# Six residual layers: ReLU and FP4 feed-forwards, latent and decayed attention

A Trainium2 kernel in raw Bass, and a series of changes to it. Each change is traced through the code, then its result is given.

The kernel keeps `k.x` for eight batches in SBUF and runs six layers over it, each engine following its own instruction stream and ordered against the others by counting semaphores. An attention layer walks the batches with `for_batches`, four groups of four heads per batch and ten units per group. In one step the tensor engine runs `natural` scores for the current group, `main` scores for the group two steps back and projections for the group two steps ahead, while ScalarE takes the exponentials, VectorE the row maxima and residuals, and GpSimd the tile sums or most of the decays. In the latent layer the sync queue copies projected queries from `k.qpair` into `k.stack`, which has its own heads for every group and is refilled once per batch. PSUM banks 6 and 7 are handed out alternately by `spare()` in the order that `jobs` gives, and `free` and `left` hold the counts the tensor engine awaits before it reuses one.

## The inputs

The reference program's inputs, by name, type and shape:

~~~text
L0_attn_x_bld: float32 [8, 512, 128]
L0_attn_Wq: float32 [128, 16, 64]
L0_attn_Wkv_down: float32 [128, 32]
L0_attn_Wk_up: float32 [32, 16, 64]
L0_attn_Wv_up: float32 [32, 16, 64]
L0_attn_Wout: float32 [16, 64, 128]
L0_ffn_W1: float32 [128, 512]
L0_ffn_b1: float32 [512]
L0_ffn_W2: float32 [512, 128]
L0_ffn_b2: float32 [128]
L1_attn_W_attn: float32 [128, 384]
L1_attn_W_proj: float32 [128, 128]
L1_ffn_w_gate: float32 [352, 128]
L1_ffn_w_up: float32 [352, 128]
L1_ffn_w_down: float32 [128, 352]
~~~

## The kernel

This version passes the check below. Parts that the changes do not touch are left out, as marked.

~~~python
from contextlib import ExitStack
import numpy as np
import concourse.bass as bass
from concourse import mybir
F32 = mybir.dt.float32
F32R = mybir.dt.float32r
BF16 = mybir.dt.bfloat16
U32 = mybir.dt.uint32
ALU = mybir.AluOpType
ACT = mybir.ActivationFunctionType
AX = mybir.AxisListType.X
P = 128
B, L, D = 8, 512, 128
T = L // P
INTER = 512
C1 = INTER // P
H = 16
G = 4
NG = H // G
LD, HD = 32, 64
HD2 = 8
FI = 352
FT = (FI + P - 1) // P
FR = FI - (FT - 1) * P
BLK = 16
EPS = 1e-5
NEG = -1e30
ROWS = 96
UNITS = 10
PCOL = (0, 512, 1024, 896)
PW = 1280
DECAYED = ((0, 384), (512, PW))
NAT_PIECES = (((0, 3, 0),), ((0, 0, 0), (0, 2, 128)), ((1, 3, 0),), ((1, 0, 0), (1, 2, 128)),
              ((0, 1, 0), (1, 1, 256)))
MAIN_PIECES = (((0, 0, 0),), ((1, 0, 0),), ((0, 1, 0), (0, 3, 384)), ((1, 1, 0), (1, 3, 384)),
               ((0, 2, 0), (1, 2, 256)))
MAGIC = 1.5 * 2.0 ** 22
SCALE_STEPS = 6
WCOLS = 2 * FT * P + FI
# ... lines 40 to 42 left out
    def __init__(self, scale, inv, mg):
        self.scale, self.inv, self.mg = scale, inv, mg
class Neighbours:
    def __init__(self, prev, cur, next):
        self.prev, self.cur, self.next = prev, cur, next
class LayerSems:
    def __init__(self, sem, i):
# ... lines 50 to 56 left out
        self.nT = sem(f"l{i}_nT")
        self.res = sem(f"l{i}_res")
class MlpSems(LayerSems):
    def __init__(self, sem, i):
        LayerSems.__init__(self, sem, i)
        self.hp = sem(f"l{i}_hp")
        self.h = sem(f"l{i}_h")
        self.xb = sem(f"l{i}_xb")
        self.y = sem(f"l{i}_y")
class AttentionSems(LayerSems):
    def __init__(self, sem, i):
        LayerSems.__init__(self, sem, i)
        self.q = sem(f"l{i}_q")
        self.qh = sem(f"l{i}_qh")
        self.ql = sem(f"l{i}_ql")
        self.nat = sem(f"l{i}_nat")
        self.mx = sem(f"l{i}_mx")
# ... lines 74 to 76 left out
        self.mr = sem(f"l{i}_mr")
        self.main = sem(f"l{i}_main")
        self.ex = sem(f"l{i}_ex")
        self.pv = sem(f"l{i}_pv")
# ... lines 81 to 84 left out
        self.bc = sem(f"l{i}_bc")
        self.yn = sem(f"l{i}_yn")
        self.out = sem(f"l{i}_out")
        self.kh = sem(f"l{i}_kh")
# ... lines 89 to 121 left out
FIRST = Neighbours(cur=True, prev=False, next=True)
MID = Neighbours(cur=True, prev=True, next=True)
LAST = Neighbours(cur=True, prev=True, next=False)
DRAIN = Neighbours(cur=False, prev=True, next=False)
def target(kind, b, par, g, lag):
    s = g - lag
    if 0 <= s < NG:
        return (b, par, s) if kind.cur else None
    if s < 0:
        return (b - 1, 1 - par, s + NG) if kind.prev else None
    return (b + 1, 1 - par, s - NG) if kind.next else None
def for_batches(eng, body):
    body(0, 0, FIRST)
    body(1, 1, MID)
    with eng.Fori(1, B // 2 - 1) as i:
        body(i * 2, 0, MID)
        body(i * 2 + 1, 1, MID)
    body(B - 2, 0, MID)
    body(B - 1, 1, LAST)
    body(B, 0, DRAIN)
def jobs(kind, g, u, latent):
    found = []
    if kind.next and (g, u) == (2, 0):
        found.append("turn")
    if kind.next and (g, u) == (3, 0) and latent:
        found.append("latent")
    if kind.next and (g, u) == (3, 1 if latent else UNITS - 1):
        found.append("values")
    if u == 2 and target(kind, 0, 0, g, 1):
        found.append("maxima")
    if u == (3 if g == 3 else 5) and target(kind, 0, 0, g, -2) and not latent:
        found.append("keys")
    if kind.prev and g == 3 and 4 <= u < 4 + NG:
        found.append("spread")
    if u == UNITS - 1 and target(kind, 0, 0, g, -2):
        found.append("queries")
    if kind.prev and (g, u) == (3, UNITS - 1):
        found.append("output")
    return found
def wait(eng, sem, count):
    if not (isinstance(count, int) and count <= 0):
        eng.wait_ge(sem, count)
def ln_raw(dve, k, s, b):
    if k.x_ready[s.layer] is not None:
        dve.wait_ge(k.x_ready[s.layer], b + 1)
    for t in range(T):
        last = dve.bn_stats(k.stats[:, t, :], k.x[:, b, t, :])
    last.then_inc(s.stat, 1)
def ln_moments(dve, k, s, b):
    dve.wait_ge(s.stat, b + 1)
    dve.memset(k.gate_dve[:, 0:1], 0.0)
    for t in range(T):
        last = dve.bn_aggr(k.mv[:, t, :], k.stats[:, t, :])
    last.then_inc(s.aggr, 1)
    dve.wait_ge(s.aggr, b + 1)
    dve.tensor_scalar(k.ve[:, :], k.mv[:, :, 1], EPS, None, ALU.add).then_inc(s.ve, 1)
def ln_stats(dve, k, s, b):
    ln_raw(dve, k, s, b)
    ln_moments(dve, k, s, b)
def ln_rstd(pool, k, s, b):
    pool.wait_ge(s.ve, b + 1)
    pool.tensor_tensor(k.rstd[:, :], k.ve[:, :], k.half_neg[:, :], ALU.pow).then_inc(s.rstd, 1)
def ln_apply(dve, k, s, b, free, tiles=range(T)):
    if tiles[0] == 0:
        dve.wait_ge(s.rstd, b + 1)
        wait(dve, free, b)
    for t in tiles:
        last = dve.tensor_scalar(k.nrm[:, t, :], k.x[:, b, t, :], k.mv[:, t, 0:1],
                                 k.rstd[:, t:t + 1], ALU.subtract, ALU.mult)
    if tiles[-1] == T - 1:
        last.then_inc(s.n, 1)
def ln_start(dve, k, s):
    ln_stats(dve, k, s, 0)
    ln_apply(dve, k, s, 0, s.tr)
def turn_tiles(pe, k, dst, src):
    for t in range(T):
        last = pe.transpose(dst[:, t * P:(t + 1) * P], src[:, t, :], k.ident[:, :])
    return last
def mlp_tensor(pe, k, s):
    def turn(b):
        pe.wait_ge(s.n, b + 1)
        wait(pe, s.nT, b)
        turn_tiles(pe, k, k.bank[4], k.nrm).then_inc(s.tr, 1)
    def body(b, more):
# ... lines 206 to 212 left out
        pe.wait_ge(s.h, b * C1 + C1)
        wait(pe, s.res, b)
        for t in range(T):
            for c in range(C1):
# ... lines 217 to 225 left out
    def turned(b):
        act.wait_ge(s.tr, b + 1)
        act.activation(k.nT[:, :], k.bank[4][:, :], ACT.Copy).then_inc(s.nT, 1)
    def body(b, more):
        for c in range(C1):
            act.wait_ge(s.hp, b * C1 + (c + 1))
            act.activation(k.hT[:, c, :], k.bank[c % 2][:, :], ACT.Relu,
                           bias=k.b1[:, c:c + 1]).then_inc(s.h, 1)
        if more:
            turned(b + 1)
# ... lines 236 to 240 left out
def mlp_vector(dve, k, s, aside=None):
    def body(b, more):
        if more:
            ln_stats(dve, k, s, b + 1)
            ln_apply(dve, k, s, b + 1, s.tr)
        dve.wait_ge(s.y, b + 1)
        dve.wait_ge(s.xb, b + 1)
        xs = k.x[:, b, :, :].rearrange("p t d -> p (t d)")
        dve.scalar_tensor_tensor(xs, k.bank[5][:, :], 0.5, xs, ALU.mult, ALU.add).then_inc(s.res, 1)
    body(0, True)
    if aside is not None:
        aside()
    with dve.Fori(1, B - 1) as b:
        body(b, True)
    body(B - 1, False)
def mlp_gpsimd(pool, k, s, aside=None):
    def body(b, more):
        if more:
            ln_rstd(pool, k, s, b + 1)
        pool.wait_ge(s.n, b + 1)
        pool.tensor_tensor(k.x[:, b, :, :], k.x[:, b, :, :],
                           k.b2[:, :].unsqueeze(1).to_broadcast([P, T, D]), ALU.add).then_inc(s.xb, 1)
    ln_rstd(pool, k, s, 0)
    if aside is not None:
        aside()
    body(0, True)
    with pool.Fori(1, B - 1) as b:
        body(b, True)
    body(B - 1, False)
def att_tensor(pe, k, s, latent):
# ... lines 271 to 274 left out
    def spare():
        i = turn_of[0]
        turn_of[0] = 1 - i
        for sem, count in free[i]:
            wait(pe, sem, count)
        return i, k.bank[6 + i]
    def queries(rows, g, j, c0, n):
        if latent:
            return k.stack[0:rows, G * g + j, c0:c0 + n]
        return k.qpair[0:rows, g, c0:c0 + n]
    def keys(rows, par, g, j, c0, n):
        if latent:
            return k.kst[0:rows, par, c0:c0 + n]
        return k.stack[0:rows, G * g + j, c0:c0 + n]
    def natural(b, par, g, u):
        n = 4 * UNITS * b + (UNITS * g + u)
        out = k.bank[u % 2]
        if u == 0:
# ... lines 293 to 296 left out
            else:
                pe.wait_ge(s.ql, NG * b + (g + 1))
                pe.wait_ge(s.kz, NG * b + (g + 1))
        wait(pe, s.mx, n - 1)
# ... lines 301 to 306 left out
    def maxima(b, par, g):
# ... lines 308 to 314 left out
        free[i] = [(s.mr, NG * b + (g + 1))]
    def main(b, par, g, u):
        n = 4 * UNITS * b + (UNITS * g + u)
        out = k.bank[2 + u % 2]
        if u == 0:
            if latent:
                pe.wait_ge(s.mst[g % 2], 32 * b + 16 * (g // 2 + 1))
            else:
                pe.wait_ge(s.mr, NG * b + (g + 1))
        wait(pe, s.ex, n - 1)
        for h, j, c in MAIN_PIECES[u % 5]:
            w = L - j * P
            head = 2 * (u // 5) + h
            pe.matmul(out[:, c:c + w], keys(key_rows, par, g, head, j * P, P),
                      queries(key_rows, g, head, j * P, w),
                      start=(h, j, c) == MAIN_PIECES[u % 5][0], stop=False)
        first, more = MAIN_PIECES[u % 5][0][2], len(MAIN_PIECES[u % 5])
        step = MAIN_PIECES[u % 5][-1][2] - first
        if more == 1:
            diagonal, mask = out[:, first:first + P], k.mask_k[:, :]
        else:
            diagonal = out[:, :].rearrange("p (n c) -> p n c", c=P)[:, first // P::step // P, :]
            mask = k.mask_k[:, :].unsqueeze(1).to_broadcast([P, 2, P])
        last = pe.matmul(diagonal, k.ident_b[:, :], mask, start=False, stop=True)
        last.then_inc(s.main, 1)
    def sums(b, par, g, j):
        if j == 0:
            if not latent:
                pe.wait_ge(s.ex, 4 * UNITS * b + UNITS * (g + 1))
            if g == 0:
                wait(pe, s.dsb, b)
        if latent and j == 1:
            pe.wait_ge(s.ps, 3 * NG * b + 3 * (g + 1))
        for h in range(G):
            if latent:
                c0, c1 = (0, P) if j == 0 else (P, L)
                src = k.probs[:, g % 2, h, 0:P] if j == 0 else k.psum[:, g % 2, h, :]
                start, stop = g == 0 and j == 0, g == NG - 1 and j == 1
            else:
                c0, c1 = j * P, L
                src = k.probs[:, g % 2, h, PCOL[j]:PCOL[j] + L - j * P]
                start, stop = g == 0 and j == 0, g == NG - 1 and j == T - 1
            last = pe.matmul(k.bank[5][h * 32:(h + 1) * 32, c0:c1], k.dsel[:, g, :], src,
                             start=start, stop=stop)
        if latent and j == 1:
            last.then_inc(s.den, 1)
        elif not latent and g == NG - 1 and j == T - 1:
            last.then_inc(s.den, 1)
    def values(b, par, g, j):
        if j == 0:
            wait(pe, s.yt, NG * b + g)
            if latent:
                pe.wait_ge(s.ex, 4 * UNITS * b + UNITS * (g + 1))
                pe.wait_ge(s.ln, b + 1)
            else:
# ... lines 370 to 383 left out
    def project(b, par, g, what):
        i, out = spare()
        pe.wait_ge(s.nT, b + 1)
        if latent:
            pe.matmul(out[:, :], k.wqk[:, g, :, :].rearrange("p c j -> p (c j)"), k.nT[:, :],
                      start=True, stop=True).then_inc(s.q, 1)
            free[i] = [(s.qh, NG * b + (g + 1)), (s.ql, NG * b + (g + 1))]
        else:
            w, done, hi, lo = ((k.wq5, s.q, s.qh, s.ql) if what == "queries" else
                               (k.wk5, s.pk, s.kh, s.kl))
            pe.matmul(out[0:ROWS, :], w[:, g, :, :].rearrange("p a c -> p (a c)"), k.nT[:, :],
                      start=True, stop=True).then_inc(done, 1)
            free[i] = [(hi, NG * b + (g + 1)), (lo, NG * b + (g + 1))]
    def turn(b):
        i, out = spare()
        pe.wait_ge(s.n, b + 1)
        turn_tiles(pe, k, out, k.nrm).then_inc(s.tr, 1)
        free[i] = [(s.nT, b + 1)]
    def latent_rows(b):
        i, out = spare()
        pe.wait_ge(s.nT, b + 1)
        pe.matmul(out[0:ROWS, :], k.wkv[:, :, :].rearrange("p a c -> p (a c)"), k.nT[:, :],
                  start=True, stop=True).then_inc(s.pk, 1)
        free[i] = [(s.kh, b + 1), (s.kl, b + 1)]
    def batch_values(b):
        i, out = spare()
        pe.wait_ge(s.nT, b + 1)
        w = LD if latent else D
        for t in range(T):
            last = pe.matmul(out[:, t * w:(t + 1) * w], k.nT[:, t * P:(t + 1) * P],
                             k.wkv[:, 0, :] if latent else k.wv5[:, :], start=True, stop=True)
        last.then_inc(s.vp, 1)
        free[i] = [(s.ln if latent else s.v, b + 1)]
    def spread(b, g):
        i, out = spare()
        if g == 0:
            pe.wait_ge(s.rd, NG * b + NG)
        pe.matmul(out[:, :], k.bsel[:, g, :], k.rden[:, :], start=True, stop=True)\
          .then_inc(s.bc, 1)
        free[i] = [(s.yn, NG * b + (g + 1))]
    def output(b, par):
        i, out = spare()
        pe.wait_ge(s.yn, NG * b + NG)
        for t in range(T):
            for g in range(NG):
                last = pe.matmul(out[:, t * P:(t + 1) * P], k.yT[:, par, g, t * P:(t + 1) * P],
                                 (k.wvo if latent else k.wp5)[:, g, :],
                                 start=(g == 0), stop=(g == NG - 1))
        last.then_inc(s.out, 1)
        free[i] = [(s.res, b + 1)]
    def body(b, par, kind):
        if kind is FIRST:
            left = [(s.ql, 2)] if latent else [(s.ql, 2), (s.kl, 2)]
        elif isinstance(b, int) and b == 1:
            left = [(s.mr, NG - 1), (s.ql, NG + 2)] if latent else [(s.v, 2), (s.ql, NG + 2)]
        else:
            left = [(s.yn, NG * b - NG) if not kind.cur else (s.ql, NG * b + 2),
                    (s.res, b - 1)]
        free[0], free[1], turn_of[0] = left, left, 0
        for g in range(NG):
            lag = [target(kind, b, par, g, n) for n in range(5)]
            ahead = target(kind, b, par, g, -2)
            for u in range(UNITS):
                if lag[0]:
                    natural(*lag[0], u)
                if lag[2]:
                    main(*lag[2], u)
                for job in jobs(kind, g, u, latent):
                    if job == "turn":
                        turn(b + 1)
                    elif job == "latent":
                        latent_rows(b + 1)
                    elif job == "values":
                        batch_values(b + 1)
                    elif job == "maxima":
                        maxima(*lag[1])
                    elif job == "spread":
                        spread(b - 1, u - 4)
                    elif job == "output":
                        output(b - 1, 1 - par)
                    else:
                        project(*ahead, job)
                if u % 2 == 1 and u < 2 * T:
                    if lag[3] and not latent:
                        sums(*lag[3], u // 2)
                    if lag[pv_lag]:
                        values(*lag[pv_lag], u // 2)
                if latent and u == UNITS - 2 and lag[3]:
                    sums(*lag[3], 0)
                    sums(*lag[3], 1)
    turn(0)
    if latent:
        latent_rows(0)
    batch_values(0)
    for g in (0, 1):
        for job in ("queries",) if latent else ("queries", "keys"):
            project(0, 0, g, job)
    for_batches(pe, body)
def att_scalar(act, k, s, latent):
    pv_lag = 3 if latent else 4
    turn_of = [0]
    def spare():
        i = turn_of[0]
        turn_of[0] = 1 - i
        return k.bank[6 + i]
    def maxima(b, par, g):
        bank = spare()
        act.wait_ge(s.mt, NG * b + (g + 1))
        if latent:
            wait(act, s.mst[g % 2], 32 * b + 16 * (g // 2))
            act.activation(k.mrow[:, g % 2, :], bank[0:2 * G, :], ACT.Copy).then_inc(s.mr, 1)
        else:
            act.activation(k.qpair[ROWS:ROWS + 2 * G, g, :], bank[ROWS:ROWS + 2 * G, :], ACT.Copy)\
               .then_inc(s.mr, 1)
    def exps(b, par, g, u):
        n = 4 * UNITS * b + (UNITS * g + u)
        if u == 0 and latent:
            wait(act, s.ps, 3 * NG * b + 3 * (g - 1))
        elif u == 0:
            wait(act, s.dc, NG * b + (g - 1))
            wait(act, s.dd, NG * b + (g - 1))
        act.wait_ge(s.main, n + 1)
        src = k.bank[2 + u % 2]
        h, j, _ = MAIN_PIECES[u % 5][0]
# ... lines 508 to 514 left out
    def project(b, par, g, what):
        bank = spare()
        if latent:
            act.wait_ge(s.q, NG * b + (g + 1))
            wait(act, s.qst[g % 2], 96 * b + 48 * (g // 2))
            act.activation(k.qpair[:, 2 * (g % 2), :], bank[:, :], ACT.Copy).then_inc(s.qh, 1)
        elif what == "queries":
            act.wait_ge(s.q, NG * b + (g + 1))
            act.activation(k.qpair[0:ROWS, g, :], bank[0:ROWS, :], ACT.Copy).then_inc(s.qh, 1)
        else:
            act.wait_ge(s.pk, NG * b + (g + 1))
            wait(act, s.kz, NG * b + (g - 1))
            act.activation(k.kst[0:ROWS, g % 2, :], bank[0:ROWS, :], ACT.Copy).then_inc(s.kh, 1)
    def turned(b):
        bank = spare()
        act.wait_ge(s.tr, b + 1)
        act.activation(k.nT[:, :], bank[:, :], ACT.Copy).then_inc(s.nT, 1)
    def latent_rows(b, par):
        bank = spare()
        act.wait_ge(s.pk, b + 1)
        act.activation(k.kst[0:ROWS, par, :], bank[0:ROWS, :], ACT.Copy).then_inc(s.kh, 1)
# ... lines 536 to 544 left out
    def body(b, par, kind):
        turn_of[0] = 0
        for g in range(NG):
            lag = [target(kind, b, par, g, n) for n in range(5)]
            ahead = target(kind, b, par, g, -2)
            for u in range(UNITS):
                if lag[2]:
                    exps(*lag[2], u)
                for job in jobs(kind, g, u, latent):
                    if job == "turn":
# ... lines 555 to 559 left out
                    elif job == "maxima":
                        maxima(*lag[1])
                    elif job in ("queries", "keys"):
                        project(*ahead, job)
                    else:
                        spare()
                if u == UNITS - 2 and lag[pv_lag]:
                    pb, pp, pg = lag[pv_lag]
                    act.wait_ge(s.pv, NG * pb + (pg + 1))
                    act.activation(k.yT[:, pp, pg, :], k.bank[4][:, :], ACT.Copy).then_inc(s.yt, 1)
# ... lines 570 to 581 left out
def att_vector(dve, k, s, latent):
    turn_of = [0]
    def spare():
        i = turn_of[0]
        turn_of[0] = 1 - i
        return k.bank[6 + i]
# ... lines 588 to 599 left out
    def split_top(b, par, g):
        dve.wait_ge(s.mx, 4 * UNITS * b + UNITS * (g + 1))
        wait(dve, s.mt, NG * b + g)
        hi, lo = k.mm[:, :, ROWS:ROWS + G], k.mm[:, :, ROWS + G:ROWS + 2 * G]
        dve.tensor_copy(hi.bitcast(F32R), k.nmax[:, g % 2, :, :]).then_inc(s.hi, 1)
        dve.wait_ge(s.hi, NG * b + (g + 1))
        dve.tensor_tensor(lo, k.nmax[:, g % 2, :, :], hi, ALU.subtract).then_inc(s.nm, 1)
    def project(b, par, g, what):
        bank = spare()
        if latent:
            dve.wait_ge(s.qh, NG * b + (g + 1))
            wait(dve, s.qst[g % 2], 96 * b + 48 * (g // 2))
            c = 2 * (g % 2)
            dve.tensor_tensor(k.qpair[:, c + 1, :], bank[:, :], k.qpair[:, c, :].bitcast(F32),
                              ALU.subtract).then_inc(s.ql, 1)
        elif what == "queries":
            dve.wait_ge(s.qh, NG * b + (g + 1))
            lo = k.qpair[32:64, g, :]
            dve.tensor_tensor(lo, bank[32:64, :], lo.bitcast(F32), ALU.subtract).then_inc(s.ql, 1)
        else:
            dve.wait_ge(s.kh, NG * b + (g + 1))
            lo = k.kst[64:96, g % 2, :]
            dve.tensor_tensor(lo, bank[64:96, :], lo.bitcast(F32), ALU.subtract).then_inc(s.kl, 1)
    def latent_rows(b, par):
        bank = spare()
        dve.wait_ge(s.kh, b + 1)
        lo = k.kst[64:96, par, :]
        dve.tensor_tensor(lo, bank[64:96, :], lo.bitcast(F32), ALU.subtract).then_inc(s.kl, 1)
    def inverse(b, n):
        c = n * P
        if n == 0:
            dve.wait_ge(s.dsb, b + 1)
            wait(dve, s.bc, NG * b)
        dve.reciprocal(k.rden[:, c:c + P], k.den_sb[:, c:c + P]).then_inc(s.rd, 1)
    def normalise(b, par, g):
        bank = spare()
        dve.wait_ge(s.bc, NG * b + (g + 1))
        dve.wait_ge(s.yt, NG * b + (g + 1))
        y = k.yT[:, par, g, :]
        dve.tensor_tensor(y, y, bank[:, :], ALU.mult).then_inc(s.yn, 1)
    def residual(b):
        bank = spare()
        dve.wait_ge(s.out, b + 1)
        xs = k.x[:, b, :, :].rearrange("p t d -> p (t d)")
        dve.tensor_tensor(xs, bank[:, :], xs, ALU.add).then_inc(s.res, 1)
    def body(b, par, kind):
        def follow(g, u):
            for job in jobs(kind, g, u, latent):
# ... lines 648 to 651 left out
                elif job == "output":
                    residual(b - 1)
                elif job in ("queries", "keys"):
                    project(*target(kind, b, par, g, -2), job)
                else:
                    spare()
        turn_of[0] = 0
        for g in range(NG):
            dec = None if latent else target(kind, b, par, g, 3)
            for u in range(UNITS):
                if kind.cur:
                    top(b, par, g, u)
                if u > 0:
                    follow(g, u - 1)
                if g == 3 and kind.prev and u < NG:
                    inverse(b - 1, u)
                if dec and u in (4, 7):
                    decay(dve, k, s, dec, G - 1, G, s.dd, (DECAYED[u == 7],))
                if g == 0 and kind.next and u == 3:
                    ln_raw(dve, k, s, b + 1)
                if g == 0 and kind.next and u == 6:
                    ln_moments(dve, k, s, b + 1)
                if g == 1 and kind.next and u in (3, 6):
                    ln_apply(dve, k, s, b + 1, s.tr, (0, 1) if u == 3 else (2, 3))
            if kind.cur:
                split_top(b, par, g)
            follow(g, UNITS - 1)
    spare()
    if latent:
        latent_rows(0, 0)
    spare()
    for g in (0, 1):
        for job in ("queries",) if latent else ("queries", "keys"):
            project(0, 0, g, job)
    for_batches(dve, body)
def decay(eng, k, s, at, h0, h1, done, pieces):
    b, par, g = at
    if pieces[0] == DECAYED[0]:
        eng.wait_ge(s.ex, 4 * UNITS * b + UNITS * (g + 1))
        wait(eng, s.pv, NG * b + (g - 1))
    for h in range(h0, h1):
# ... lines 693 to 697 left out
def att_gpsimd(pool, k, s, latent):
    def mask_keys(b, par, g):
        if isinstance(b, int) and b == 0:
            pool.wait_ge(k.hmade, 1)
        pool.wait_ge(s.kl, NG * b + (g + 1))
        wait(pool, s.main, 4 * UNITS * b - 4 * UNITS + UNITS * (g + 1))
        pool.tensor_tensor(k.gate_pool[:, g:g + 1], k.half_neg[:, 0:1], k.half_neg[:, 1:2],
                           ALU.mult)
        for j in range(G):
            last = pool.tensor_scalar(k.stack[0:ROWS, G * g + j, :],
                                      k.kst[0:ROWS, g % 2, :].bitcast(F32),
                                      k.hmask[0:ROWS, j:j + 1], 1.0, ALU.mult, ALU.mult)
        last.then_inc(s.kz, 1)
    def sum_tiles(b, par, g):
        n = 3 * NG * b + 3 * g
        p, out = k.probs[:, g % 2, :, :], k.psum[:, g % 2, :, :]
        pool.wait_ge(s.ex, 4 * UNITS * b + UNITS * (g + 1))
        wait(pool, s.den, NG * b + (g - 1))
        pool.tensor_tensor(out, p[:, :, P:L], p[:, :, PCOL[1]:PCOL[1] + 3 * P], ALU.add)\
            .then_inc(s.ps, 1)
        pool.wait_ge(s.ps, n + 1)
        pool.tensor_tensor(out[:, :, P:], out[:, :, P:], p[:, :, PCOL[2]:PCOL[2] + 2 * P], ALU.add)\
            .then_inc(s.ps, 1)
        pool.wait_ge(s.ps, n + 2)
        pool.tensor_tensor(out[:, :, 2 * P:], out[:, :, 2 * P:], p[:, :, PCOL[3]:PCOL[3] + P],
                           ALU.add).then_inc(s.ps, 1)
    def body(b, par, kind):
        for g in range(NG):
            if g == 1 and kind.next:
                ln_rstd(pool, k, s, b + 1)
            if latent:
                at = target(kind, b, par, g, 3)
                if at:
                    sum_tiles(*at)
            else:
                dec = target(kind, b, par, g, 3)
                if dec:
                    decay(pool, k, s, dec, 0, G - 1, s.dc, DECAYED)
                ahead = target(kind, b, par, g, -2)
                if ahead:
                    mask_keys(*ahead)
    ln_rstd(pool, k, s, 0)
    if not latent:
        mask_keys(0, 0, 0)
        mask_keys(0, 0, 1)
    for_batches(pool, body)
def att_sync(sp, k, s):
    def project(b, par, g):
        c, heads = 2 * (g % 2), slice(G * g, G * g + G)
        sp.wait_ge(s.qh, NG * b + (g + 1))
        for r in (0, 64):
            sp.dma_start(k.stack[r:r + LD, heads, :].bitcast(F32), k.qpair[:, c, :].bitcast(F32))\
              .then_inc(s.qst[g % 2], 16)
        sp.wait_ge(s.ql, NG * b + (g + 1))
        sp.dma_start(k.stack[32:64, heads, :].bitcast(F32), k.qpair[:, c + 1, :].bitcast(F32))\
          .then_inc(s.qst[g % 2], 16)
    def body(b, par, kind):
        for g in range(NG):
            rows = target(kind, b, par, g, 1)
            if rows:
                rb, _, rg = rows
                sp.wait_ge(s.mr, NG * rb + (rg + 1))
                sp.dma_start(k.stack[ROWS:ROWS + 2, G * rg:G * rg + G, :].bitcast(F32),
                             k.mrow[:, rg % 2, :].bitcast(F32)).then_inc(s.mst[rg % 2], 16)
            ahead = target(kind, b, par, g, -2)
            if ahead:
                project(*ahead)
    project(0, 0, 0)
    project(0, 0, 1)
    for_batches(sp, body)
def unit_of(b, pair, more):
    return 3 * b + 1 + (0 if pair == 0 else 2 if more else 1)
def fp4_tensor(pe, k, s):
    def turn(b, unit):
        pe.wait_ge(s.pq, 3 * unit + 3)
        wait(pe, s.nT, b)
        turn_tiles(pe, k, k.bank[7], k.xq).then_inc(s.tr, 1)
    def gate_up(b, t):
        if t % 2 == 0:
            wait(pe, s.hm, 2 * b + t // 2)
        for i in range(2):
            last = pe.matmul(k.bank[2 * (t % 2) + i][:, 0:FI], k.nT[:, t * P:(t + 1) * P],
                             k.wgu[:, i, :], start=True, stop=True)
        last.then_inc(s.gu, 1)
    def down(b, pair, more, between=None):
        pe.wait_ge(s.pq, 3 * unit_of(b, pair, more) + 3)
        for t in range(2):
# ... lines 785 to 788 left out
            last.then_inc(s.ht, 1)
        if between is not None:
            between()
        for t in range(2):
            n = 2 * pair + t
            pe.wait_ge(s.hT, T * b + (n + 1))
            if n == 0:
                wait(pe, s.res, b)
            for c in range(FT):
                w = P if c < FT - 1 else FR
# ... lines 799 to 801 left out
    def body(b, more, first=False):
        pe.wait_ge(s.nT, b + 1)
        for t in (0, 1):
            gate_up(b, t)
        if not first:
            down(b - 1, 1, True)
        for t in (2, 3):
            gate_up(b, t)
        down(b, 0, more)
        if more:
            turn(b + 1, 3 * b + 2)
# ... lines 813 to 818 left out
def fp4_scalar(act, k, s):
    def turned(b):
        act.wait_ge(s.tr, b + 1)
        act.activation(k.nT[:, :], k.bank[7][:, :], ACT.Copy).then_inc(s.nT, 1)
    def gate(b, t):
        act.wait_ge(s.gu, T * b + (t + 1))
        if t % 2 == 0:
            wait(act, s.hm, 2 * b + t // 2)
        act.activation(k.sg[:, t % 2, :], k.bank[2 * (t % 2)][:, 0:FI], ACT.Silu).then_inc(s.sg, 1)
    def copy_h(b, t):
        bank = k.bank[4 + t % 2]
        act.wait_ge(s.ht, T * b + (t + 1))
        wait(act, s.dn, T * b + (t - 1))
        act.activation(k.hqT[0:FR, t % 2, FT - 1, :], bank[0:FR, (FT - 1) * P:FT * P], ACT.Copy)
        act.activation(k.hqT[:, t % 2, 0:FT - 1, :].rearrange("p c t -> p (c t)"),
                       bank[:, 0:(FT - 1) * P], ACT.Copy).then_inc(s.hT, 1)
    def body(b, more, first=False):
        for t in (0, 1):
            gate(b, t)
        if not first:
            for t in (2, 3):
                copy_h(b - 1, t)
# ... lines 841 to 853 left out
def fp4_vector(dve, k, s):
# ... lines 855 to 880 left out
    def norm(b, unit, before):
        dve.wait_ge(s.n, b + 1)
        wait(dve, s.pq, 3 * (before + 1))
        quantise(unit, k.nrm[:, :, :].rearrange("p t (n c) -> p (t n) c", c=BLK), k.xn,
                 k.xquant)
    def residual(b):
        dve.wait_ge(s.dn, T * b + T)
        xs = k.x[:, b, :, :].rearrange("p t d -> p (t d)")
        dve.scalar_tensor_tensor(xs, k.bank[6][:, :], 0.5, xs, ALU.mult, ALU.add).then_inc(s.res, 1)
    def body(b, more, first=False):
        if more:
# ... lines 892 to 905 left out
def fp4_gpsimd(pool, k, s):
    def round_to_grid(unit, xn, q, out):
        n = 3 * unit
        nb = xn.shape[1]
        pool.wait_ge(s.dq, SCALE_STEPS * unit + SCALE_STEPS)
        pool.tensor_tensor(xn, xn, q.mg, ALU.add).then_inc(s.pq, 1)
        pool.wait_ge(s.pq, n + 1)
        pool.tensor_tensor(xn, xn, q.mg, ALU.subtract).then_inc(s.pq, 1)
        pool.wait_ge(s.pq, n + 2)
        pool.tensor_tensor(out, xn, q.scale.unsqueeze(2).to_broadcast([P, nb, BLK]), ALU.mult)\
            .then_inc(s.pq, 1)
    def tiles(b, pair, more):
        h = k.h[:, pair, :, :].rearrange("p t (n c) -> p (t n) c", c=BLK)
        round_to_grid(unit_of(b, pair, more), h, k.hquant[pair], h)
    def norm(b, unit):
        wait(pool, s.tr, b)
        round_to_grid(unit, k.xn, k.xquant,
                      k.xq[:, :, :].rearrange("p t (n c) -> p (t n) c", c=BLK))
    def body(b, more):
        if more:
            ln_rstd(pool, k, s, b + 1)
        tiles(b, 0, more)
        if more:
            norm(b + 1, 3 * b + 2)
        tiles(b, 1, more)
    ln_rstd(pool, k, s, 0)
    norm(0, 0)
    body(0, True)
    with pool.Fori(1, B - 1) as b:
        body(b, True)
    body(B - 1, False)
def build(nc, a, layers=6):
    ctx = ExitStack()
    with ctx:
        k = Buffers()
        def sb(name, shape, dt=F32):
            return ctx.enter_context(nc.sbuf_tensor(name, shape, dt))
        def sem(name):
            return ctx.enter_context(nc.semaphore(name))
        k.bank = [ctx.enter_context(nc.psum_tensor(f"bank{i}", [P, 512], F32)) for i in range(8)]
# ... lines 946 to 1008 left out
        def quant_buffers(n):
            nb = n // BLK
            return Quant(scale=cut(nb), inv=cut(nb), mg=cut(n).rearrange("p (n c) -> p n c", c=BLK))
# ... lines 1012 to 1027 left out
        S = [kinds[i](sem, i) for i in range(layers)]
        k.x_ready = [None] + [s.res for s in S[:-1]]
        ld_x0, ld_x, ld_mlp, ld_att, ld_w4, ld_l4 = (
            sem(n) for n in ("ld_x0", "ld_x", "ld_mlp", "ld_att", "ld_w4", "ld_l4"))
# ... lines 1032 to 1039 left out
        @block.sync
        def _(sp):
            def load(dst, src, done):
                sp.dma_start(dst, src).then_inc(done, 16)
            load(k.x[:, 0, :, :], x_dram[0], ld_x0)
            load(k.w1[:, :], a["L0_ffn_W1"], ld_mlp)
            sp.dma_start(k.b1[:, :], a["L0_ffn_b1"].rearrange("(c p) -> p c", p=P),
                         allow_slow_non_contiguous=True).then_inc(ld_mlp, 16)
            load(k.w2[:, :, :], a["L0_ffn_W2"].rearrange("(c p) n -> p c n", p=P), ld_mlp)
# ... lines 1049 to 1057 left out
            for i in range(3):
                load(k.wkv[:, i, :], a["L0_attn_Wkv_down"], ld_att)
            sp.wait_ge(zeroed, 1)
            gate = w4[:, 0:FT * P].rearrange("p (c n) -> p c n", c=FT)
            up = w4[:, FT * P:2 * FT * P].rearrange("p (c n) -> p c n", c=FT)
# ... lines 1063 to 1072 left out
            if layers > 1:
                att_sync(sp, k, S[1])
            if layers > 4:
                sp.wait_ge(made, 2)
                for g in range(NG):
                    sp.dma_start(k.stack[ROWS:ROWS + 2 * G, G * g:G * g + G, :].bitcast(F32),
                                 pat[0:2 * G, :, :]).then_inc(placed, 16)
            for b in range(B):
                sp.wait_ge(S[-1].res, b + 1)
                sp.dma_start(out_dram[b], k.x[:, b, :, :]).then_inc(stored, 16)
            sp.wait_ge(stored, 16 * B)
        @block.gpsimd
        def _(pool):
# ... lines 1086 to 1100 left out
                               base=0, pattern=[[-1, P]], channel_multiplier=1).then_inc(made, 1)
            def selectors():
                pool.affine_select(out=k.ident_b[:, :], in_=k.ident_b[:, :], compare_op=ALU.not_equal,
                                   fill=1.0, base=0, pattern=[[-1, P]], channel_multiplier=1)\
                    .then_inc(picked, 1)
                last = k.mask_q[:, L - P:]
                pool.affine_select(out=last, in_=last, compare_op=ALU.is_ge,
                                   fill=NEG, base=0, pattern=[[-1, P]], channel_multiplier=1)\
                    .then_inc(picked, 1)
                pool.affine_select(out=k.mask_k[:, :], in_=k.mask_k[:, :], compare_op=ALU.is_ge,
                                   fill=NEG, base=0, pattern=[[1, P]], channel_multiplier=-1)\
                    .then_inc(picked, 1)
                sel = k.bsel[:, :, :].rearrange("p g (h c) -> p g h c", h=G)
                pool.affine_select(out=sel, in_=sel, compare_op=ALU.not_equal, fill=1.0, base=0,
                                   pattern=[[-1, NG], [-32, G], [0, LD]], channel_multiplier=1)\
                    .then_inc(picked, 1)
                for g in range(NG):
                    pool.memset(k.dsel[:, g, g:g + 1], 1.0).then_inc(picked, 1)
                pool.memset(k.dsel[:, :, G:], 1.0).then_inc(picked, 1)
                pool.affine_select(out=hm4, in_=hm4, compare_op=ALU.is_ge, fill=0.0, base=0,
                                   pattern=[[-32, 4], [-HD2, G]], channel_multiplier=1)\
                    .then_inc(by_pool, 1)
                pool.wait_ge(by_pool, 1)
                pool.affine_select(out=hm4, in_=hm4, compare_op=ALU.is_ge, fill=0.0, base=HD2 - 1,
                                   pattern=[[32, 4], [HD2, G]], channel_multiplier=-1)\
                    .then_inc(by_pool, 1)
                pool.wait_ge(ld_mlp, 64)
                pool.tensor_scalar(k.b2[:, :], k.b2[:, :], 0.5, 1.0, ALU.mult, ALU.mult)\
                    .then_inc(by_pool, 1)
                pool.wait_ge(by_pool, 3)
            mlp_gpsimd(pool, k, S[0], selectors)
            if layers > 1:
                att_gpsimd(pool, k, S[1], True)
            if layers > 2:
                pool.wait_ge(S[1].res, B)
                pool.memset(pat[0:2 * G, :, :], 0.0).then_inc(by_pool, 1)
                for half in range(2):
                    pool.wait_ge(by_pool, 4 + half)
                    done = by_pool if half == 0 else made
                    pool.affine_select(out=pat[0:2 * G, :, :], in_=pat[0:2 * G, :, :],
                                       compare_op=ALU.not_equal, fill=1.0, base=-G * half,
                                       pattern=[[-1, G], [0, L]], channel_multiplier=1).then_inc(done, 1)
                mlp_gpsimd(pool, k, S[2])
            if layers > 3:
                fp4_gpsimd(pool, k, S[3])
            if layers > 4:
                pool.wait_ge(S[3].res, B)
                pool.memset(k.pdec[:, :, :, 384:512], 0.0).then_inc(by_pool, 1)
                att_gpsimd(pool, k, S[4], False)
            if layers > 5:
                pool.wait_ge(S[4].res, B)
                fp4_gpsimd(pool, k, S[5])
        @block.scalar
        def _(act):
            act.wait_ge(ld_mlp, 64)
            mlp_scalar(act, k, S[0])
            if layers > 1:
                act.wait_ge(pe_w, 1)
                for i in range(2):
                    act.activation(wqT[:, 4 * i:4 * i + 4, :].rearrange("p n d -> p (n d)"),
                                   k.bank[i][:, :], ACT.Copy)
                act.wait_ge(pe_w, 2)
                act.activation(wkT.rearrange("p n c -> p (n c)"), k.bank[2][:, 0:256], ACT.Copy)
                act.activation(wvT.rearrange("p n c -> p (n c)"), k.bank[2][:, 256:512], ACT.Copy)\
                   .then_inc(act_w, 1)
                act.wait_ge(ld_l4, 16 * (3 + H))
                for i in range(3):
                    act.activation(k.wq5[:, :, i, :], wattn[:, 0:D].rearrange("p (g c) -> p g c", g=NG),
                                   ACT.Copy, scale=float(HD2) ** -0.5)
                    act.activation(k.wk5[:, :, i, :],
                                   wattn[:, D:2 * D].rearrange("p (g c) -> p g c", g=NG), ACT.Copy)
                act.wait_ge(pe_w, 3)
                for g in range(NG):
                    for odd in range(2):
                        act.activation(k.wqk[:, g, :, :].rearrange("p c (n o) -> p o n c", o=2)[:, odd],
                                       k.bank[3 - 2 * odd][:, g * 2 * LD:(g + 1) * 2 * LD]
                                       .rearrange("p (n c) -> p n c", n=2),
# ... lines 1178 to 1198 left out
            def link(ins):
                links[0] += 1
                ins.then_inc(dve_w, 1)
                dve.wait_ge(dve_w, links[0])
# ... lines 1203 to 1248 left out
        def _(pe):
# ... lines 1250 to 1252 left out
            if layers > 1:
                pe.wait_ge(S[0].res, B)
                pe.wait_ge(ld_att, 16 * 8)
                pe.wait_ge(picked, 5 + NG)
# ... lines 1257 to 1278 left out
            if layers > 2:
                pe.wait_ge(S[1].res, B)
                mlp_tensor(pe, k, S[2])
            if layers > 3:
                pe.wait_ge(S[2].res, B)
                pe.wait_ge(w4q, 1)
                for i in range(2):
# ... lines 1286 to 1296 left out
            if layers > 4:
                pe.wait_ge(S[3].res, B)
                pe.wait_ge(placed, 64)
                att_tensor(pe, k, S[4], False)
            if layers > 5:
                pe.wait_ge(S[4].res, B)
                fp4_tensor(pe, k, S[5])
_INS = ['L0_attn_x_bld', 'L0_attn_Wq', 'L0_attn_Wkv_down', 'L0_attn_Wk_up', 'L0_attn_Wv_up',
        'L0_attn_Wout', 'L0_ffn_W1', 'L0_ffn_b1', 'L0_ffn_W2', 'L0_ffn_b2', 'L1_attn_W_attn',
        'L1_attn_W_proj', 'L1_ffn_w_gate', 'L1_ffn_w_up', 'L1_ffn_w_down']
def kernel(**inputs):
# ... lines 1308 to 1312 left out
    for name in _INS:
        arr = _np.ascontiguousarray(inputs[name])
        arrays[f"in_{name}"] = arr
        aps[name] = nc.dram_tensor(f"in_{name}", arr.shape, F32, kind="ExternalInput").ap()
    arrays["in_decay"] = decay_table()
    aps["decay"] = nc.dram_tensor("in_decay", (P, PW), F32, kind="ExternalInput").ap()
    aps["out"] = nc.dram_tensor("out_x", (B, L, D), F32, kind="ExternalOutput").ap()
# ... lines 1320 to 1323 left out
~~~

## The check

Each version is built for the chip and then run in the instruction-level simulator with its race detector on. The run must end, and the outputs must be finite and agree with the reference within bounds. A version can fail by a data race (a PSUM bank conflict among them), a semaphore race, a deadlock, NaN or inf, wrong values, a read of memory that it has not written, or a refusal by the build. The simulator fills memory that was never written with NaN and refuses most reads of bytes that still belong to an earlier tile.

## Change 1, to the kernel above

~~~diff
--- before.py
+++ after.py
@@ -149,11 +149,11 @@
         found.append("values")
     if u == 2 and target(kind, 0, 0, g, 1):
         found.append("maxima")
-    if u == (3 if g == 3 else 5) and target(kind, 0, 0, g, -2) and not latent:
-        found.append("keys")
+    if u == (3 if g == 3 else 5) and target(kind, 0, 0, g, -2):
+        found.append("queries" if latent else "keys")
     if kind.prev and g == 3 and 4 <= u < 4 + NG:
         found.append("spread")
-    if u == UNITS - 1 and target(kind, 0, 0, g, -2):
+    if u == UNITS - 1 and target(kind, 0, 0, g, -2) and not latent:
         found.append("queries")
     if kind.prev and (g, u) == (3, UNITS - 1):
         found.append("output")
@@ -437,7 +437,7 @@
         elif isinstance(b, int) and b == 1:
             left = [(s.mr, NG - 1), (s.ql, NG + 2)] if latent else [(s.v, 2), (s.ql, NG + 2)]
         else:
-            left = [(s.yn, NG * b - NG) if not kind.cur else (s.ql, NG * b + 2),
+            left = [(s.yn, NG * b - NG) if latent or not kind.cur else (s.ql, NG * b + 2),
                     (s.res, b - 1)]
         free[0], free[1], turn_of[0] = left, left, 0
         for g in range(NG):
@@ -744,6 +744,7 @@
 def att_sync(sp, k, s):
     def project(b, par, g):
         c, heads = 2 * (g % 2), slice(G * g, G * g + G)
+        wait(sp, s.main, 4 * UNITS * b - 4 * UNITS + UNITS * (g + 1))
         sp.wait_ge(s.qh, NG * b + (g + 1))
         for r in (0, 64):
             sp.dma_start(k.stack[r:r + LD, heads, :].bitcast(F32), k.qpair[:, c, :].bitcast(F32))\
~~~

The latent layer's query projection moves from the last unit of a group to unit 3 or 5, its carried-over bank waits switch from `s.ql` to `s.yn`, and `att_sync` gains a wait on `s.main`. Two things are to be checked: whether every `main` reading `k.stack` finishes before `att_sync.project` overwrites it, and whether `left` covers the last readers of both spare banks.

In the latent layer `main` reads its queries from `k.stack[0:rows, G * g + j, c0:c0 + n]`, and `att_sync.project` overwrites those heads one batch later. The projection is now issued at unit 5 or 3, while `main` of batch b - 1 and the same group runs on to unit 9 of that step. Unit 9 has n = 40(b - 1) + 10g + 9, and every unit adds one, so it brings `s.main` to 40b - 40 + 10(g + 1), the count in the new `wait`. For batch 0 the count is at most 0 and is skipped. The `s.mst` transfer that this `main` needs was queued one step earlier, ahead of the wait.

A middle body makes 2 + 2 + 3 + 9 = 16 calls of `spare()`. The 15th is `spread` of group 3 on bank 6 and the 16th is `output` on bank 7, both for batch b - 2 as seen from body b. Their readers bring `s.yn` to 4(b - 2) + 4 = `NG * b - NG` and `s.res` to b - 1. `left` lays both counts on both banks.

Verdict: it passes the check.

Result: the version passed the check.

## Change 2, on top of change 1

~~~diff
--- before.py
+++ after.py
@@ -437,7 +437,7 @@
         elif isinstance(b, int) and b == 1:
             left = [(s.mr, NG - 1), (s.ql, NG + 2)] if latent else [(s.v, 2), (s.ql, NG + 2)]
         else:
-            left = [(s.yn, NG * b - NG) if latent or not kind.cur else (s.ql, NG * b + 2),
+            left = [(s.yn, NG * b - NG) if not kind.cur else (s.ql, NG * b + 2),
                     (s.res, b - 1)]
         free[0], free[1], turn_of[0] = left, left, 0
         for g in range(NG):
~~~

For latent batches from the third on, the first entry of `left` goes back from the `s.yn` count to `s.ql` at `NG * b + 2`; the drain keeps `s.yn`. Two things are to be checked: whether the last `normalise` read of a spare bank is ordered before that bank's next matmul, and whether `s.ql` reaches the awaited count without needing later tensor-engine work.

In the version it starts from, body b - 1 ends with `spread(b - 2, 3)` on bank 6 and `output(b - 2)` on bank 7. `normalise` reads bank 6 and raises `s.yn` to 4(b - 2) + 4 = 4b - 4, a count that `left` no longer names. But before its matmuls `output` itself runs `pe.wait_ge(s.yn, NG * b + NG)`, which for batch b - 2 is 4b - 4. Every matmul of body b stands behind that wait on the tensor queue, so the last `normalise` read has ended. Bank 7 stays covered by `(s.res, b - 1)`.

`s.ql` at 4b + 2 belongs to queries (b, 1), whose matmul was issued in body b - 1 at group 3, unit 3. ScalarE copies it, then VectorE waits for `s.qh` and for `s.qst[1]` at 96b. Groups 1 and 3 add 48 each, so 96b is complete with (b - 1, 3). Those transfers are queued in group step 1 of body b - 1 and need `s.main` at 40(b - 1), reached by `main` of (b - 2, 3) in that same step. No tensor work of body b is involved.

Verdict: it passes the check.

Result: the version passed the check.

## Change 3, to the kernel above

~~~diff
--- before.py
+++ after.py
@@ -437,7 +437,7 @@
         elif isinstance(b, int) and b == 1:
             left = [(s.mr, NG - 1), (s.ql, NG + 2)] if latent else [(s.v, 2), (s.ql, NG + 2)]
         else:
-            left = [(s.yn, NG * b - NG) if not kind.cur else (s.ql, NG * b + 2),
+            left = [(s.yn, NG * b - NG) if latent or not kind.cur else (s.ql, NG * b + 2),
                     (s.res, b - 1)]
         free[0], free[1], turn_of[0] = left, left, 0
         for g in range(NG):
@@ -744,6 +744,7 @@
 def att_sync(sp, k, s):
     def project(b, par, g):
         c, heads = 2 * (g % 2), slice(G * g, G * g + G)
+        wait(sp, s.main, 4 * UNITS * b - 4 * UNITS + UNITS * (g + 1))
         sp.wait_ge(s.qh, NG * b + (g + 1))
         for r in (0, 64):
             sp.dma_start(k.stack[r:r + LD, heads, :].bitcast(F32), k.qpair[:, c, :].bitcast(F32))\
~~~

Latent batches from the third on wait for `s.yn` instead of `s.ql` in `left`, and `att_sync.project` first waits for `s.main`; the query projection stays at the last unit. Two things are to be checked: whether the last query projection's bank has been read by both engines before `maxima` reuses it, and whether the `s.main` count is reached without depending on the transfers behind it.

At group 3, unit 9, `jobs` lists "queries" before "output", so they are the 15th and 16th calls of `spare()`, on banks 6 and 7. The next body's `maxima` takes bank 6 and waits for `s.yn` at 4b - 4 and `s.res` at b - 1. ScalarE reads the projection first and raises `s.qh` to 4b + 2; VectorE's `project` awaits that count before its own read. In the same `follow` VectorE then runs `residual(b - 2)`, which brings `s.res` to b - 1. The Trainium skill's PSUM page gives VectorE a strict FIFO queue and matmuls that complete in program order. `s.res` at b - 1 therefore stands behind both reads.

In one step the tensor engine runs `main` for the group whose heads the projection of that step refills one batch later. That `main` waits for `s.mst`, whose transfer the sync queue issued one step before. Unit 9 of `main` precedes the unit 9 projection, so the `s.qh` count on the following line already implies 40b - 40 + 10(g + 1). The new wait holds back no transfer that `main` needs.

Verdict: it passes the check.

Result: the version passed the check.

## Change 4, on top of change 1

~~~diff
--- before.py
+++ after.py
@@ -437,8 +437,7 @@
         elif isinstance(b, int) and b == 1:
             left = [(s.mr, NG - 1), (s.ql, NG + 2)] if latent else [(s.v, 2), (s.ql, NG + 2)]
         else:
-            left = [(s.yn, NG * b - NG) if latent or not kind.cur else (s.ql, NG * b + 2),
-                    (s.res, b - 1)]
+            left = [(s.yn, NG * b - NG) if latent else (s.ql, NG * b + 2), (s.res, b - 1)]
         free[0], free[1], turn_of[0] = left, left, 0
         for g in range(NG):
             lag = [target(kind, b, par, g, n) for n in range(5)]
@@ -463,6 +462,8 @@
                         output(b - 1, 1 - par)
                     else:
                         project(*ahead, job)
+                if lag[2]:
+                    main(*lag[2], u)
                 if u % 2 == 1 and u < 2 * T:
                     if lag[3] and not latent:
                         sums(*lag[3], u // 2)
~~~

A call to `main` is added after the job loop while the earlier call stays, and `left` now picks `s.yn` or `s.ql` by `latent` alone. Two things are to be checked: whether `s.main` still rises once per unit as `exps` counts it, and whether in `DRAIN` of the non-latent layer `s.ql` can reach `NG * b + 2`.

Each call of `main` ends in `last.then_inc(s.main, 1)`, and both calls of a unit pass the same u, so `s.main` rises by two per unit. `exps` counts one: it waits for n + 1. In `FIRST`, at group 2, unit 0, `lag[2]` is (0, 0, 0) and n = 0. The first call fills `k.bank[2]` and brings `s.main` to 1, which lets `exps` read that bank. The tensor engine goes on through `turn(1)` and then writes bank 2 again in the second call. Its guard `wait(pe, s.ex, n - 1)` has count -1 and is skipped, and the `s.mst` wait is already met.

Nothing orders ScalarE's read of bank 2 against that second write. The Trainium skill's PSUM page names this a bank collision, with wrong data on the chip.

In `DRAIN` of the non-latent layer b is 8, so `left` asks for `s.ql` at 34. Eight batches of four groups raise it to 32, and `maxima` would wait forever. That layer is `S[4]`, while the race stands in `S[1]` and is met first.

Verdict: it fails with a data race.

Result: the version failed with a data race.

~~~text
PsumBankConflict: PSUM bank conflict (core 0): Activation READ(bank2) and the earlier PE WRITE(bank2) both use PSUM bank 2, partitions 0-31, and nothing orders them: the earlier instruction is PE instruction #306 and engine Activation is only synchronized with PE instructions through #300. Two engines may not access one 2048-byte PSUM bank within the same 32-partition quadrant at the same time, reads included and whether or not their bytes overlap (here partitions 0-127 on PE and 0-127 on Activation): the bank is one single-ported RAM per partition and the hardware does not arbitrate. On trn2 the NEFF runs to completion and NRT reports TRAINIUM_NC_ERROR_TYPE_PSUM_COLLISION (NRT_EXEC_COMPLETED_WITH_ERR, code 1004), a colliding read can return corrupted data and a colliding Activation or DVE write is mostly dropped; measured for every pairing of a PE write, an Activation read or write and a DVE read or write in one block, clean across quadrants and across banks. Order the two with a semaphore wait, or put them on different banks. (neuron-cc's scheduler fences such pairs, in a pass concourse does not run; Tile serializes the accesses to each PSUM bank.)
[cut]
~~~
